# A change to a kernel

A Trainium2 kernel in raw Bass. Each change is traced through the code before it is run; then its result is given, and at the end why.

## The inputs

From the reference program:

~~~python
kernel_name = 'mk_adaln_d1_jaxref_r8_e9b776'
~~~

The reference program's inputs, by name, type and shape:

~~~text
L0_attn_x: float32 [4, 1024, 128]
L0_attn_W_up: float32 [128, 128]
L0_attn_W_v: float32 [128, 128]
L0_attn_W_proj: float32 [128, 128]
L0_attn_identity: float32 [128]
L0_attn_W_scan_raw: float32 [128, 128]
L0_ffn_gate_w: float32 [128, 8]
L0_ffn_w1: float32 [8, 128, 512]
L0_ffn_w2: float32 [8, 512, 128]
L0_c: float32 [4, 128]
L0_wmod: float32 [128, 768]
~~~

## The kernel

This version passes the check below. Parts that the changes do not touch are left out, as marked.

~~~python
from contextlib import ExitStack
import concourse.bass as bass
from concourse import mybir
F32 = mybir.dt.float32
I32 = mybir.dt.int32
ALU = mybir.AluOpType
ACT = mybir.ActivationFunctionType
AX = mybir.AxisListType.X
P = 128
LANES = 4
GROW, GROW_STEPS = (3.4445, -4.7750, 2.0315), 11
POLISH, POLISH_STEPS = (1.875, -1.25, 0.375), 3
POLAR_STEPS = GROW_STEPS + POLISH_STEPS
def adaln_block(nc, x, W_up, W_v, W_proj, identity, W_scan_raw, gate_w, w1, w2, c, wmod, out):
    B, T, C = x.shape
    E, _, F = w1.shape
    J = T // P
    HD = C // LANES
    KEYS = LANES - 1
    FC = F // P
    SCALE = float(HD) ** -0.5
    LEVELS = T.bit_length() - 1
    SPLIT = 2
    STEPS_BESIDE, STEPS_AFTER = 3, 2
    assert C == P and J == 8
    SLOTS = 2 * J
    PAIRS = B // 2
    BLOCKS = 2 * SLOTS + E - 1
    MOST = 2 * P * J // P
    CHUNK = 8
    CHUNKS = -(-BLOCKS // CHUNK)
    ZERO_ROWS = 13
    assert BLOCKS % ZERO_ROWS == 0
    order = [(b, n) for pair in range(0, B, 2) for n in range(LEVELS) for b in (pair, pair + 1)]
    SA, CA, GA, SB, CB, GB = range(6)
    with ExitStack() as ctx:
        def sb(name, shape, dt=F32):
            return ctx.enter_context(nc.sbuf_tensor(name, shape, dt))
        def ps(name, shape):
            return ctx.enter_context(nc.psum_tensor(name, shape, F32))
        def sem(name):
            return ctx.enter_context(nc.semaphore(name))
# ... lines 43 to 59 left out
        before = sb("before", [P, E, E])
# ... lines 61 to 69 left out
        q_sb = sb("q_sb", [P, B, J, C])
        v_sb = sb("v_sb", [P, B, J, C])
        left = sb("left", [P, 2, J, C])
# ... lines 73 to 80 left out
        score = sb("score", [P, 2, J, LANES, KEYS])
        low = sb("low", [P, 2, J, LANES])
        shifted = sb("shifted", [P, 2, J, LANES, LANES])
# ... lines 84 to 88 left out
        z_sq = both
        ms = sb("ms", [P, 2, J, LANES])
        arg = sb("arg", [P, 2, J, LANES])
        ln_arg = sb("ln_arg", [P, 2, J, LANES])
        guess = sb("guess", [P, 2, J, LANES])
        newton = sb("newton", [P, 2, J, LANES])
        root = sb("root", [P, 2, J, LANES])
# ... lines 96 to 127 left out
        row = sb("row", [P, PAIRS, 2, SLOTS], I32)
# ... lines 129 to 135 left out
        sorted_h = [nc.dram_tensor(f"sorted_h{i}", (BLOCKS * P, C), F32).ap() for i in range(PAIRS)]
        sorted_y = [nc.dram_tensor(f"sorted_y{i}", (BLOCKS * P, C), F32).ap() for i in range(PAIRS)]
# ... lines 138 to 157 left out
        hid_t_full, hid_t_ready, y_full, y_ready = (
            sem("hid_t_full"), sem("hid_t_ready"), sem("y_full"), sem("y_ready"))
        zeros_ready, zeroed = sem("zeros_ready"), sem("zeroed")
        rows_in, rows_out = [sem("rows_in0"), sem("rows_in1")], [sem("rows_out0"), sem("rows_out1")]
        scattered = [sem(f"scattered{i}") for i in range(PAIRS)]
        gathered = [sem(f"gathered{b}") for b in range(B)]
        centred_ready, sq_ready, var_ready, var_ln, var_exp, h_ready = (
            sem("centred_ready"), sem("sq_ready"), sem("var_ready"), sem("var_ln"), sem("var_exp"), sem("h_ready"))
        left_in = [sem("left_in0"), sem("left_in1")]
        keys_ready, both_ready, pool_prod, own_prod = (
            sem("keys_ready"), sem("both_ready"), sem("pool_prod"), sem("own_prod"))
        summed, terms_ready, pool_sum = sem("summed"), sem("terms_ready"), sem("pool_sum")
        shifted_ready, expo_ready, z_ready, zsq_ready = (
            sem("shifted_ready"), sem("expo_ready"), sem("z_ready"), sem("zsq_ready"))
        arg_ready, guess_ready, scaled_ready, state_ready = (
            sem("arg_ready"), sem("guess_ready"), sem("scaled_ready"), sem("state_ready"))
        qv_ready, lead_ready, route_exp, chosen_ready, place_ready = (
            sem("qv_ready"), sem("lead_ready"), sem("route_exp"), sem("chosen_ready"), sem("place_ready"))
        final_ready, stored = sem("final_ready"), sem("stored")
        dve_done, act_done, pool_done = sem("dve_done"), sem("act_done"), sem("pool_done")
        T_EARLY, V_EARLY = 3, 2
        t_use, v_use = {}, {}
        for b in range(B):
            t_use["h", b], t_use["v", b] = 2 * len(t_use) + T_EARLY, 2 * len(t_use) + T_EARLY + 2
            v_use["q", b] = len(v_use) + V_EARLY
        beside = {}
        def put(position, *item):
            beside.setdefault(position, []).append(item)
        for pair in range(PAIRS):
            b0, b1 = 2 * pair, 2 * pair + 1
# ... lines 188 to 200 left out
            put(at + 4, "gate", b0)
            put(at + 4, "inverse_root", b1)
            put(at + 4, "modulate", b1)
            put(at + 4, "rank", b0)
            put(at + 5, "route_exp", b0)
            put(at + 5, "gate", b1)
            put(at + 5, "weigh", b0)
            put(at + 5, "rank", b1)
            put(at + 6, "route_exp", b1)
            put(at + 6, "weigh", b1)
            put(at + 7, "count", pair)
            put(at + 7, "place", pair)
            for k in range(4):
                put(at + 7 + k, "scatter", pair, k)
            put(at + 12, "load", pair * CHUNKS)
            put(at + 12, "load", pair * CHUNKS + 1)
        steps = [(pair, i) for pair in range(PAIRS) for i in range(BLOCKS + 3)]
        last_stage = len(order) - 1
        position = 2 * LEVELS + 12
        for i in range(BLOCKS + 3):
            put(position, "step", 0, i)
            if i % (STEPS_BESIDE if position <= last_stage else STEPS_AFTER) == (
                    STEPS_BESIDE if position <= last_stage else STEPS_AFTER) - 1:
                position += 1
        last = 2 * LEVELS * PAIRS + 12
        for i in range(BLOCKS + 3):
            put(last, "step", 1, i)
        for pair in range(PAIRS):
            for b in (2 * pair, 2 * pair + 1):
                put(last + 1 + b, "gather", b)
                put(last + 1 + b, "final", b)
        positions = max(beside) + 1
        h_users = [(("h", b), ("q", b)) for b in range(B)]
        for n in range(positions):
            if n < len(order):
                t_use[order[n]], v_use[order[n]] = 2 * len(t_use) + T_EARLY, len(v_use) + V_EARLY
            for kind, *of in beside.get(n, ()):
                if kind == "proj":
                    t_use["qv", of[0]], v_use["proj", of[0]] = 2 * len(t_use) + T_EARLY, len(v_use) + V_EARLY
                    h_users.append((("qv", of[0]), ("proj", of[0])))
                if kind == "gate":
                    t_use["h2", of[0]], v_use["gate", of[0]] = 2 * len(t_use) + T_EARLY, len(v_use) + V_EARLY
                    h_users.append((("h2", of[0]), ("gate", of[0])))
                if kind == "count":
                    v_use["count", of[0]] = len(v_use) + V_EARLY
        def run_beside(n, does):
            for kind, *of in beside.get(n, ()):
                if kind in does:
                    does[kind](*of)
        def centre_step(b):
            return 3 * b if b else 0
        def variance_step(b):
            return 3 * b + 1 if b else 1
        def scale_step(b):
            return 3 * b + 2 if b else 2
        def transpose_step(b):
            return 3 * b + 4
        def left_dmas(level):
            return 3 if (1 << level) < J else 2
        def left_count(b, level):
            earlier = [n for (bb, n) in order[:order.index((b, level)) + 1] if bb % 2 == b % 2]
            return 16 * sum(left_dmas(n) for n in earlier)
        block = ctx.enter_context(nc.Block())
        @block.sync
        def _(sp):
            sp.dma_start(scan_raw[:], W_scan_raw).then_inc(polar_in, 16)
            sp.dma_start(wmod_sb, wmod).then_inc(mod_in, 16)
            for b in range(B):
                sp.dma_start(x_sb[:, b], x[b].rearrange("(p j) c -> p j c", j=J)).then_inc(x_in, 16)
            sp.dma_start(w1_sb[:], w1.rearrange("e c f -> c e f")).then_inc(experts_in, 16)
            sp.dma_start(w2_sb[:], w2.rearrange("e (k p) c -> p e k c", p=P)).then_inc(experts_in, 16)
            sp.wait_ge(zeros_ready, 1)
            for pair in range(PAIRS):
                for a in range(BLOCKS // ZERO_ROWS):
                    sp.dma_start(sorted_h[pair].rearrange("(p a) c -> p (a c)", p=P)
                                 [:, a * ZERO_ROWS * C:(a + 1) * ZERO_ROWS * C], zeros).then_inc(zeroed, 16)
            sp.wait_ge(ident_ready, 1)
            for n, (b, level) in enumerate(order):
                d = 1 << level
                if level == 0:
                    sp.wait_ge(v_free, v_use["q", b] + 1)
                    if b >= 2:
                        sp.wait_ge(state_ready, order.index((b - 2, LEVELS - 1)) + 1)
                else:
                    sp.wait_ge(state_ready, order.index((b, level - 1)) + 1)
                dst, src = left[:, b % 2], q_sb[:, b]
                if d < J:
                    sp.dma_start(dst[:, d:J], src[:, 0:J - d]).then_inc(left_in[b % 2], 16)
                    sp.dma_start(dst[1:P, 0:d], src[0:P - 1, J - d:J]).then_inc(left_in[b % 2], 16)
                    sp.dma_start(dst[0:1, 0:d], ident[0:1, 0:d]).then_inc(left_in[b % 2], 16)
                else:
                    a = d // J
                    sp.dma_start(dst[a:P], src[0:P - a]).then_inc(left_in[b % 2], 16)
                    sp.dma_start(dst[0:a], ident[0:a]).then_inc(left_in[b % 2], 16)
            for b in range(B):
                sp.wait_ge(final_ready, b + 1)
                sp.dma_start(out[b].rearrange("(p j) c -> p j c", j=J), x_sb[:, b]).then_inc(stored, 16)
            sp.wait_ge(stored, 16 * B)
        @block.gpsimd
        def _(pool):
            nc.gpsimd.memset(eye[:], 0.0).then_inc(pool_done, 1)
            nc.gpsimd.memset(before[:], 0.0).then_inc(pool_done, 1)
            pool.wait_ge(pool_done, 2)
            nc.gpsimd.affine_select(out=eye[:], in_=eye[:], compare_op=ALU.not_equal, fill=1.0, base=0,
                                    pattern=[[-1, P]], channel_multiplier=1).then_inc(consts, 1)
            nc.gpsimd.affine_select(out=before[:], in_=before[:], compare_op=ALU.is_ge, fill=1.0, base=0,
                                    pattern=[[-1, E], [1, E]], channel_multiplier=0).then_inc(consts, 1)
            nc.gpsimd.memset(zeros, 0.0).then_inc(zeros_ready, 1)
            nc.gpsimd.memset(upper[:], 0.0).then_inc(pool_done, 1)
            pool.wait_ge(pool_done, 3)
            nc.gpsimd.affine_select(out=upper[:], in_=upper[:], compare_op=ALU.is_ge, fill=1.0, base=0,
                                    pattern=[[-1, P]], channel_multiplier=1).then_inc(consts, 1)
            nc.gpsimd.iota(many_i[:], [[P, MOST]], base=0, channel_multiplier=0).then_inc(consts, 1)
            nc.gpsimd.iota(block_no_i[:], [[1, BLOCKS]], base=0, channel_multiplier=0).then_inc(consts, 1)
            pool.wait_ge(ident_in, 16)
            nc.gpsimd.tensor_copy(ident[:], ident_row[:].rearrange("p (j c) -> p j c", j=1)
                                  .to_broadcast([P // 2, J, C])).then_inc(ident_ready, 1)
            tt = nc.gpsimd.tensor_tensor
            def differences(n):
                b, level = order[n]
                if level == 0:
                    pool.wait_ge(v_free, v_use["q", b] + 1)
                else:
                    pool.wait_ge(state_ready, order.index((b, level - 1)) + 1)
                if n >= 1:
                    pool.wait_ge(own_prod, n)
                    pool.wait_ge(pool_prod, n)
                q4 = q_sb[:, b].rearrange("p j (l d) -> p j l d", l=LANES)
                tt(keys[:], q4[:, :, 1:LANES, :], q4[:, :, 0:1, :].to_broadcast([P, J, KEYS, HD]),
                   ALU.subtract).then_inc(keys_ready, 1)
            def products(n):
                b, level = order[n]
                s = b % 2
                pool.wait_ge(left_in[s], left_count(b, level))
                for half in range(2):
                    at = slice(half * J // 2, (half + 1) * J // 2)
                    tt(both[:, s, at], q_sb[:, b, at], left[:, s, at], ALU.add).then_inc(both_ready, 1)
                pool.wait_ge(keys_ready, n + 1)
                if n >= 1:
                    pool.wait_ge(summed, 2 * n)
                l4 = left[:, s].rearrange("p j (l d) -> p j l d", l=LANES)
                for l in range(SPLIT, LANES):
                    last = tt(prod[:, :, l], l4[:, :, l:l + 1, :].to_broadcast([P, J, KEYS, HD]), keys[:], ALU.mult)
                last.then_inc(pool_prod, 1)
            def add_terms(n):
                s = order[n][0] % 2
                pool.wait_ge(terms_ready, n + 1)
                tt(z[:, s].rearrange("p j (l d) -> p j l d", l=LANES), terms[:, :, :, 0], terms[:, :, :, 1],
                   ALU.add).then_inc(pool_sum, 1)
            def finish(n):
                b, level = order[n]
                s = b % 2
                pool.wait_ge(scaled_ready, n + 1)
                tt(q_sb[:, b], left[:, s], z[:, s], ALU.add).then_inc(state_ready, 1)
            def scatter(pair, part):
                if part == 0:
                    pool.wait_ge(place_ready, pair + 1)
                    pool.wait_ge(zeroed, 16 * PAIRS * (BLOCKS // ZERO_ROWS))
                for k in range(2):
                    for i in range(part * SLOTS // 4, (part + 1) * SLOTS // 4):
                        nc.gpsimd.indirect_dma_start(
                            out=sorted_h[pair], out_offset=bass.IndirectOffsetOnAxis(ap=row[:, pair, k, i:i + 1], axis=0),
                            in_=q_sb[:, 2 * pair + i // J, i % J, :], in_offset=None,
                            bounds_check=BLOCKS * P - 1).then_inc(scattered[pair], 16)
            def gather(b):
                pair = b // 2
                for a in range(2):
                    pool.wait_ge(rows_out[a], 16 * ((CHUNKS * (pair + 1) + 1 - a) // 2))
                for k, dst in ((0, v_sb), (1, q_sb)):
                    for j in range(J):
                        i = (b % 2) * J + j
                        nc.gpsimd.indirect_dma_start(
                            out=dst[:, b, j, :], out_offset=None, in_=sorted_y[pair],
                            in_offset=bass.IndirectOffsetOnAxis(ap=row[:, pair, k, i:i + 1], axis=0),
                            bounds_check=BLOCKS * P - 1).then_inc(gathered[b], 16)
            differences(0)
            products(0)
            differences(1)
            for n in range(positions):
                if n < len(order):
                    add_terms(n)
                    if n + 1 < len(order):
                        products(n + 1)
                    finish(n)
                    if n + 2 < len(order):
                        differences(n + 2)
                run_beside(n, {"scatter": scatter, "gather": gather})
        @block.scalar
        def _(act):
            act.dma_start(ct[:], c.rearrange("b c -> c b"), allow_slow_non_contiguous=True).then_inc(mod_in, 16)
            act.dma_start(w_raw[:, 0], W_up).then_inc(weights_in, 16)
            act.dma_start(w_raw[:, 1], W_v).then_inc(weights_in, 16)
            act.dma_start(w_raw[:, 2], W_proj).then_inc(weights_in, 16)
            act.dma_start(gate[:], gate_w).then_inc(weights_in, 16)
            act.dma_start(ident_row[:], identity.rearrange("(a c) -> a c", a=1)
                          .to_broadcast([P // 2, C])).then_inc(ident_in, 16)
            nc.scalar.preload_act_table_set("natural_log_exp_and_others")
            act.wait_ge(mod_in, 32)
            nc.scalar.activation(ct_e[:], ct[:], ACT.Exp, scale=-1.0).then_inc(silu_exp, 1)
            def modulation_out(b):
                area, full, free = ((ps_t, t_full, t_free), (ps_v, v_full, v_free))[b % 2]
                act.wait_ge(full, b // 2 + 1)
                nc.scalar.activation(mod[:, b].rearrange("p (a m) c -> p a (m c)", a=2),
                                     area[:].rearrange("p (a n) -> p a n", a=2)[:, :, 0:3 * C],
                                     ACT.Copy).then_inc(free, 1)
            def weights_out():
                act.wait_ge(t_full, 3)
                nc.scalar.activation(w_t[:], ps_t[:, 0:3 * P].rearrange("p (n c) -> p n c", n=3),
                                     ACT.Copy).then_inc(t_free, 1)
            def evacuate(dst, key, halves=(0, 1)):
                for half in halves:
                    at = slice(half * 512, (half + 1) * 512)
                    act.wait_ge(t_full, t_use[key] + half + 1)
                    nc.scalar.activation(dst[:, at], ps_t[:, at], ACT.Copy).then_inc(t_free, 1)
            def q_out(b):
                act.wait_ge(v_full, v_use["q", b] + 1)
                nc.scalar.activation(q_sb[:, b].rearrange("p j c -> p (j c)"), ps_v[:], ACT.Copy).then_inc(v_free, 1)
            def v_out(b):
                evacuate(v_sb[:, b].rearrange("p j c -> p (j c)"), ("v", b))
            def squares(k):
                act.wait_ge(centred_ready, k + 1)
                b = k % B
                nc.scalar.activation(q_sb[:, b], v_sb[:, b], ACT.Square, scale=float(C) ** -0.5).then_inc(sq_ready, 1)
            def inverse_root(k):
                act.wait_ge(var_ready, k + 1)
                b = k % B
                nc.scalar.activation(stat[:, b, 2], stat[:, b, 1], ACT.Ln).then_inc(var_ln, 1)
                act.wait_ge(var_ln, k + 1)
                nc.scalar.activation(stat[:, b, 3], stat[:, b, 2], ACT.Exp, scale=-0.5).then_inc(var_exp, 1)
# ... lines 430 to 460 left out
            def root_guess(n):
                s = order[n][0] % 2
                act.wait_ge(arg_ready, n + 1)
                nc.scalar.activation(ln_arg[:, s], arg[:, s], ACT.Ln).then_inc(act_done, 1)
                act.wait_ge(act_done, n + 2)
                nc.scalar.activation(guess[:, s], ln_arg[:, s], ACT.Exp, scale=-0.5).then_inc(guess_ready, 1)
            def square_out(n):
                s = order[n][0] % 2
                act.wait_ge(z_ready, n + 1)
                nc.scalar.activation(z_sq[:, s], z[:, s], ACT.Square, scale=float(HD) ** -0.5).then_inc(zsq_ready, 1)
            def transposed_out(use):
                at = [key for key, _ in h_users].index(use)
                act.wait_ge(v_full, v_use[h_users[at - 1][1]] + 1)
                evacuate(h_t, use)
            def proj(b):
                transposed_out(("qv", b))
                act.wait_ge(v_full, v_use["proj", b] + 1)
                nc.scalar.activation(v_sb[:, b].rearrange("p j c -> p (j c)"), ps_v[:], ACT.Copy).then_inc(v_free, 1)
            def gate_out(b):
                transposed_out(("h2", b))
                act.wait_ge(v_full, v_use["gate", b] + 1)
                nc.scalar.activation(logit[:, b % 2].rearrange("p j e -> p (j e)"), ps_v[:, 0:J * E],
                                     ACT.Copy).then_inc(v_free, 1)
            def exponentials(b):
                act.wait_ge(lead_ready, b + 1)
                nc.scalar.activation(route_e[:, b % 2], logit[:, b % 2], ACT.Exp).then_inc(route_exp, 1)
            def count(pair):
                act.wait_ge(v_full, v_use["count", pair] + 1)
                nc.scalar.activation(counts[:].rearrange("p a n -> p (a n)"), ps_v[:, 0:2 * E * SLOTS],
                                     ACT.Copy).then_inc(v_free, 1)
            def chunk(dram, q):
                first = (q % CHUNKS) * CHUNK
                n = min(CHUNK, BLOCKS - first)
                return (dram[q // CHUNKS][first * P:(first + n) * P].rearrange("(k p) c -> p k c", p=P),
                        rows_sb[:, q % 2, 0:n])
            def load(q):
                if q >= 2:
                    act.wait_ge(rows_out[q % 2], 16 * (q // 2))
                if q % CHUNKS < 2:
                    act.wait_ge(scattered[q // CHUNKS], 16 * 2 * SLOTS)
                src, dst = chunk(sorted_h, q)
                act.dma_start(dst, src).then_inc(rows_in[q % 2], 16)
            def store(q):
                dst, src = chunk(sorted_y, q)
                act.dma_start(dst, src).then_inc(rows_out[q % 2], 16)
            def expert_step(pair, i):
                g = pair * BLOCKS + i
# ... lines 508 to 534 left out
            for n in range(positions):
# ... lines 536 to 538 left out
                if n < len(order):
# ... lines 540 to 545 left out
                    if n >= 1:
                        root_guess(n - 1)
                    act.wait_ge(shifted_ready, n + 1)
                    nc.scalar.activation(expo[:, s], shifted[:, s], ACT.Exp, scale=SCALE).then_inc(expo_ready, 1)
                run_beside(n, {"proj": proj, "squares": lambda b: squares(B + b), "gate": gate_out,
                               "inverse_root": lambda b: inverse_root(B + b), "route_exp": exponentials,
# ... lines 552 to 555 left out
        def _(pe):
            def transposes(src, key, ready=None):
                pe.wait_ge(t_free, t_use[key])
                for half in range(2):
                    if ready is not None:
                        pe.wait_ge(*ready[half])
                    for j in range(half * J // 2, (half + 1) * J // 2):
                        last = nc.tensor.transpose(ps_t[:, j * P:(j + 1) * P], src[:, j], eye[:])
                    last.then_inc(t_full, 1)
            def products(src_t, rhs, key, width, t_key):
                pe.wait_ge(v_free, v_use[key])
                for j in range(J):
                    if j % (J // 2) == 0:
                        pe.wait_ge(t_free, t_use[t_key] + j // (J // 2) + 1)
                    last = nc.tensor.matmul(ps_v[:, j * width:(j + 1) * width], src_t[:, j * P:(j + 1) * P], rhs,
                                            start=True, stop=True)
                last.then_inc(v_full, 1)
            def modulation(b):
                area, full, free = ((ps_t, t_full, t_free), (ps_v, v_full, v_free))[b % 2]
                if b == 0:
                    pe.wait_ge(silu_ready, 1)
                if b >= 2:
                    pe.wait_ge(free, 1)
                for a in range(2):
                    last = nc.tensor.matmul(area[:, a * 512:a * 512 + 3 * C], ct_silu[:, b:b + 1].to_broadcast([P, P]),
                                            wmod_sb[:, a * 3 * C:(a + 1) * 3 * C], start=True, stop=True)
                last.then_inc(full, 1)
            def weights():
                pe.wait_ge(weights_in, 64)
                pe.wait_ge(t_free, 2)
                for n in range(3):
                    last = nc.tensor.transpose(ps_t[:, n * P:(n + 1) * P], w_raw[:, n], eye[:])
                last.then_inc(t_full, 1)
            def qv_piece(b, i):
                if i == 0:
                    pe.wait_ge(v_free, v_use["q", b])
                    pe.wait_ge(t_free, t_use["h", b] + 2)
                if i < 8:
                    area, full = (ps_v, v_full) if i < 4 else (ps_t, t_full)
                    for j in (2 * (i % 4), 2 * (i % 4) + 1):
                        last = nc.tensor.matmul(area[:, j * P:(j + 1) * P], h_t[:, j * P:(j + 1) * P], w_t[:, i // 4],
                                                start=True, stop=True)
                    if i == 3 or i >= 4 and i % 2:
                        last.then_inc(full, 1)
            def beside(k, gap):
                if gap == 2 and k < 2:
# ... lines 602 to 612 left out
            pe.wait_ge(polar_in, 16)
            nc.tensor.matmul(ps_h[:, 0, 0:P], scan_raw[:], scan_raw[:], start=True, stop=True).then_inc(gram_done, 1)
            pe.wait_ge(norm_sum, 1)
            pe.wait_ge(dve_const, 3)
            nc.tensor.matmul(ps_h[:, 1, 0:1], ones[:], norm_in[:], start=True, stop=True).then_inc(norm_total, 1)
            pe.wait_ge(consts, 2)
            nc.tensor.transpose(ps_h[:, 0, P:2 * P], scan_raw[:], eye[:]).then_inc(gram_done, 1)
            for k in range(POLAR_STEPS):
                pe.wait_ge(next_copied, k + 1)
                pe.wait_ge(next_t_copied, k + 1)
                nc.tensor.matmul(ps_h[:, 0, 0:P], polar[:, 0], polar[:, 0], start=True, stop=True).then_inc(gram_done, 1)
                beside(k, 0)
                pe.wait_ge(gram_copied, k + 1)
                nc.tensor.matmul(ps_h[:, 1, 0:P], gram[:], gram[:], start=True, stop=True).then_inc(square_done, 1)
                beside(k, 1)
                pe.wait_ge(poly_ready, k + 1)
                nc.tensor.matmul(ps_y[:, 0, 0:P], polar[:, 1], poly[:], start=True, stop=True)
                nc.tensor.matmul(ps_y[:, 1, 0:P], poly[:], polar[:, 1], start=True, stop=True).then_inc(next_done, 1)
                beside(k, 2)
            for gap in range(9):
                beside(POLAR_STEPS + gap // 3, gap % 3)
            pe.wait_ge(w_scan_ready, 1)
            def proj(b):
                pe.wait_ge(qv_ready, b + 1)
                transposes(q_sb[:, b], ("qv", b))
                products(h_t, w_t[:, 2], ("proj", b), C, ("qv", b))
            def gate_products(b):
                pe.wait_ge(h_ready, B + b + 1)
                transposes(q_sb[:, b], ("h2", b))
                products(h_t, gate[:], ("gate", b), E, ("h2", b))
            def count(pair):
                pe.wait_ge(chosen_ready, 2 * pair + 2)
                pe.wait_ge(v_free, v_use["count", pair])
                each = chosen[:].rearrange("p e i -> p (e i)")
                nc.tensor.matmul(ps_v[:, 0:E * SLOTS], upper[:], each, start=True, stop=True)
                nc.tensor.matmul(ps_v[:, E * SLOTS:2 * E * SLOTS], ones[:], each, start=True,
                                 stop=True).then_inc(v_full, 1)
            def expert(pair, i):
                return nc.tensor.value_load(expert_of[0:1, pair, i:i + 1], min_val=0, max_val=E - 1)
            def expert_step(pair, i):
# ... lines 653 to 664 left out
                if 0 <= i - 1 < BLOCKS:
# ... lines 666 to 669 left out
                    nc.tensor.matmul(ps_h[:, 0], rows_t[:, (g - 1) % 2], w1_sb[:, bass.ds(e, 1), :]
                                     .rearrange("p a f -> p (a f)"), start=True, stop=True).then_inc(hid_full, 1)
                if 0 <= i - 2 < BLOCKS:
                    pe.wait_ge(hid_ready, g - 1)
                    if g >= 3:
                        pe.wait_ge(hid_t_ready, g - 2)
                    for f in range(FC):
                        last = nc.tensor.transpose(ps_h[:, 1, f * P:(f + 1) * P], hid[:, g % 2, f * P:(f + 1) * P],
                                                   eye[:])
                    last.then_inc(hid_t_full, 1)
                if 0 <= i - 3 < BLOCKS:
                    e = expert(pair, i - 3)
# ... lines 682 to 684 left out
                    for f in range(FC):
                        last = nc.tensor.matmul(ps_y[:, 1, 0:C], hid_t[:, (g - 3) % 2, f],
                                                w2_sb[:, bass.ds(e, 1), f, :].rearrange("p a c -> p (a c)"),
                                                start=(f == 0), stop=(f == FC - 1))
                    last.then_inc(y_full, 1)
            for n in range(positions):
                if n < len(order):
# ... lines 692 to 696 left out
        def _(dve):
            count = [0]
            def step(ins):
                ins.then_inc(dve_done, 1)
                count[0] += 1
                return count[0]
            def after(n):
                dve.wait_ge(dve_done, n)
            tt, ts, stt = nc.vector.tensor_tensor, nc.vector.tensor_scalar, nc.vector.scalar_tensor_tensor
            nc.vector.memset(ones[:], 1.0).then_inc(dve_const, 1)
            for l in range(LANES):
                last = nc.vector.memset(lane_sq[:, :, l:l + 1], float((l + 1) ** 2))
            last.then_inc(dve_const, 1)
            dve.wait_ge(consts, 1)
            after(step(ts(eye_grow[:], eye[:], GROW[0], None, ALU.mult)))
            ts(eye_polish[:], eye[:], POLISH[0], None, ALU.mult).then_inc(dve_const, 1)
            nc.vector.memset(none[:], 0.0)
            nc.vector.memset(expert_end[:], 0.0)
# ... lines 715 to 724 left out
            dve.wait_ge(norm_total, 1)
            ts(norm_in[:], ps_h[:, 1, 0:1], 1e-18, None, ALU.max).then_inc(norm_total, 1)
            def rows(b, m):
                return mod[:, b, m:m + 1, :].to_broadcast([P, J, C])
            def per_token(a):
                return a.rearrange("p (j c) -> p j c", c=1).to_broadcast([P, J, C])
            def centre(k, b):
                n = step(nc.vector.tensor_reduce(stat[:, b, 0], x_sb[:, b], AX, ALU.add))
                after(n)
                stt(out=v_sb[:, b], in0=per_token(stat[:, b, 0]), scalar=-1.0 / C, in1=x_sb[:, b], op0=ALU.mult,
                    op1=ALU.add).then_inc(centred_ready, 1)
            def variance(k, b):
                dve.wait_ge(sq_ready, k + 1)
                n = step(nc.vector.tensor_reduce(stat[:, b, 4], q_sb[:, b], AX, ALU.add))
                after(n)
                ts(stat[:, b, 1], stat[:, b, 4], 1e-5, None, ALU.add).then_inc(var_ready, 1)
            def modulate(k, b, scale_row, shift_row):
                dve.wait_ge(var_exp, k + 1)
# ... lines 743 to 752 left out
                after(n)
                tt(q_sb[:, b], v_sb[:, b], rows(b, shift_row), ALU.add).then_inc(h_ready, 1)
            def scale_rows():
                for m in (CA, CB):
                    n = step(ts(mod[:, :, m], mod[:, :, m], 1.0, None, ALU.add))
                after(n)
            def gate_rows():
                for m in (GA, GB):
                    n = step(ts(sign, mod[:, :, m], 0.0, 2.0, ALU.is_ge, ALU.mult))
                    n = step(stt(out=size, in0=mod[:, :, m], scalar=-1.0, in1=mod[:, :, m], op0=ALU.mult, op1=ALU.max))
                    after(n)
                    n = step(ts(size, size, 0.25, None, ALU.max))
                    after(n)
                    n = step(stt(out=mod[:, :, m], in0=sign, scalar=-1.0, in1=size, op0=ALU.add, op1=ALU.mult))
                    after(n)
# ... lines 768 to 797 left out
            gate_rows()
            dve.wait_ge(zeroed, 16 * PAIRS * (BLOCKS // ZERO_ROWS))
            def scores(n):
                b, level = order[n]
                s = b % 2
                dve.wait_ge(keys_ready, n + 1)
                dve.wait_ge(left_in[s], left_count(b, level))
                l4 = left[:, s].rearrange("p j (l d) -> p j l d", l=LANES)
                for l in range(SPLIT):
                    last = tt(prod[:, :, l], l4[:, :, l:l + 1, :].to_broadcast([P, J, KEYS, HD]), keys[:], ALU.mult)
                last.then_inc(own_prod, 1)
            def join(n):
                s = order[n][0] % 2
                dve.wait_ge(pool_sum, n + 1)
                dve.wait_ge(v_free, v_use[order[n]] + 1)
                z4 = z[:, s].rearrange("p j (l d) -> p j l d", l=LANES)
                tt(z4, z4, terms[:, :, :, 2], ALU.add).then_inc(z_ready, 1)
            def sum_products(n, own):
                s = order[n][0] % 2
                dve.wait_ge(own_prod if own else pool_prod, n + 1)
                lanes = slice(0, SPLIT) if own else slice(SPLIT, LANES)
                nc.vector.tensor_reduce(score[:, s, :, lanes], prod[:, :, lanes], AX, ALU.add).then_inc(summed, 1)
            def soften(n):
                s = order[n][0] % 2
                dve.wait_ge(summed, 2 * n + 2)
                k = step(nc.vector.tensor_reduce(low[:, s], score[:, s], AX, ALU.max, negate=True))
                after(k)
                k = step(ts(shifted[:, s, :, :, 0], low[:, s], 0.0, None, ALU.min))
                after(k)
                tt(shifted[:, s, :, :, 1:], score[:, s], shifted[:, s, :, :, 0:1].to_broadcast([P, J, LANES, KEYS]),
                   ALU.add).then_inc(shifted_ready, 1)
            def mean_square(n):
                o = order[n][0] % 2
                dve.wait_ge(zsq_ready, n + 1)
                k = step(nc.vector.tensor_reduce(ms[:, o], z_sq[:, o].rearrange("p j (l d) -> p j l d", l=LANES),
                                                 AX, ALU.add))
                after(k)
                stt(out=arg[:, o], in0=ms[:, o], scalar=1e-8, in1=lane_sq[:], op0=ALU.add,
                    op1=ALU.mult).then_inc(arg_ready, 1)
            def normalise(n):
                s = order[n][0] % 2
                dve.wait_ge(guess_ready, n + 1)
                k = step(tt(newton[:, s], guess[:, s], guess[:, s], ALU.mult))
                after(k)
                k = step(stt(out=newton[:, s], in0=newton[:, s], scalar=-0.5, in1=arg[:, s], op0=ALU.mult, op1=ALU.mult))
                after(k)
                k = step(stt(out=root[:, s], in0=newton[:, s], scalar=1.5, in1=guess[:, s], op0=ALU.add, op1=ALU.mult))
                after(k)
                z4 = z[:, s].rearrange("p j (l d) -> p j l d", l=LANES)
                tt(z4, z4, root[:, s].rearrange("p j (l d) -> p j l d", d=1).to_broadcast([P, J, LANES, HD]),
                   ALU.mult).then_inc(scaled_ready, 1)
            def mix(n):
                b, level = order[n]
                s = b % 2
                dve.wait_ge(expo_ready, n + 1)
                k = step(nc.vector.tensor_reduce(total[:, s], expo[:, s], AX, ALU.add))
                after(k)
                k = step(nc.vector.reciprocal(recip[:, s], total[:, s]))
                after(k)
                k = step(tt(att[:, s], expo[:, s, :, :, 1:], recip[:, s].rearrange("p j (l m) -> p j l m", m=1)
                            .to_broadcast([P, J, LANES, KEYS]), ALU.mult))
                after(k)
                dve.wait_ge(v_full, v_use[b, level] + 1)
                v4 = ps_v[:].rearrange("p (j m d) -> p j m d", m=LANES, d=HD)
                for m in range(KEYS):
                    last = tt(terms[:, :, :, m], att[:, s, :, :, m:m + 1].to_broadcast([P, J, LANES, HD]),
                              v4[:, :, 1 + m:2 + m].to_broadcast([P, J, LANES, HD]), ALU.mult)
                    if m == 1:
                        last.then_inc(terms_ready, 1)
                after(step(last))
                tt(terms[:, :, :, 2], terms[:, :, :, 2], v4[:, :, 0:1].to_broadcast([P, J, LANES, HD]),
                   ALU.add).then_inc(v_free, 1)
            def qv(b):
                dve.wait_ge(state_ready, order.index((b, LEVELS - 1)) + 1)
                tt(q_sb[:, b], q_sb[:, b], v_sb[:, b], ALU.mult).then_inc(qv_ready, 1)
            def residual(b):
                dve.wait_ge(v_free, v_use["proj", b] + 1)
                k = step(tt(v_sb[:, b], v_sb[:, b], rows(b, GA), ALU.mult))
                after(k)
                k = step(tt(x_sb[:, b], x_sb[:, b], v_sb[:, b], ALU.add))
                after(k)
                centre(B + b, b)
# ... lines 880 to 917 left out
            def place_rows(pair):
# ... lines 919 to 957 left out
                after(k)
                nc.vector.tensor_copy(row[:, pair], row_f[:]).then_inc(place_ready, 1)
            def final(b):
                dve.wait_ge(gathered[b], 16 * 2 * J)
                step(tt(v_sb[:, b], v_sb[:, b], per_token(weight[:, b, 0]), ALU.mult))
                k = step(tt(q_sb[:, b], q_sb[:, b], per_token(weight[:, b, 1]), ALU.mult))
                after(k)
                k = step(tt(v_sb[:, b], v_sb[:, b], q_sb[:, b], ALU.add))
                after(k)
                k = step(tt(v_sb[:, b], v_sb[:, b], rows(b, GB), ALU.mult))
                after(k)
                tt(x_sb[:, b], v_sb[:, b], x_sb[:, b], ALU.add).then_inc(final_ready, 1)
            for n in range(positions):
                if n < len(order):
                    scores(n)
                if 1 <= n <= len(order):
                    mean_square(n - 1)
                if n < len(order):
                    sum_products(n, own=True)
                if 1 <= n <= len(order):
                    normalise(n - 1)
                if n < len(order):
                    sum_products(n, own=False)
                    soften(n)
                    mix(n)
                    join(n)
                run_beside(n, {"qv": qv, "residual": residual, "variance": lambda b: variance(B + b, b),
                               "modulate": lambda b: modulate(B + b, b, CB, SB), "rank": rank_experts,
                               "weigh": weigh, "place": place_rows, "final": final})
_INS = ['L0_attn_x', 'L0_attn_W_up', 'L0_attn_W_v', 'L0_attn_W_proj', 'L0_attn_identity', 'L0_attn_W_scan_raw',
        'L0_ffn_gate_w', 'L0_ffn_w1', 'L0_ffn_w2', 'L0_c', 'L0_wmod']
_OUTS = [((4, 1024, 128), 'float32')]
def kernel(**inputs):
    import numpy as _np
    import concourse.bacc as _bacc
    from concourse import mybir as _mybir
# ... lines 994 to 996 left out
    for name in _INS:
        a = _np.ascontiguousarray(inputs[name])
        arrays[f"in_{name}_dram"] = a
        args.append(nc.dram_tensor(f"in_{name}_dram", a.shape, _mybir.dt.from_np(a.dtype), kind="ExternalInput").ap())
    for i, (shape, dtype) in enumerate(_OUTS):
        dt = _mybir.dt.from_np(_np.dtype(dtype))
        args.append(nc.dram_tensor(f"out_{i}_dram", shape, dt, kind="ExternalOutput").ap())
# ... lines 1004 to 1008 left out
~~~

## The check

Each version is built for the chip and then run in the instruction-level simulator with its race detector on. The run must end, and the outputs must be finite and agree with the reference within bounds. A version can fail by a data race, a semaphore race, a deadlock, NaN or inf, wrong values, a read of memory that it has not written, or a refusal by the build. The simulator fills memory that was never written with NaN and refuses most reads of bytes that still belong to an earlier tile.

## Change 1, to the kernel above

~~~diff
--- before.py
+++ after.py
@@ -22,6 +22,7 @@
     LEVELS = T.bit_length() - 1
     SPLIT = 2
     STEPS_BESIDE, STEPS_AFTER = 3, 2
+    SCATTERS = 4
     assert C == P and J == 8
     SLOTS = 2 * J
     PAIRS = B // 2
@@ -169,8 +170,8 @@
         summed, terms_ready, pool_sum = sem("summed"), sem("terms_ready"), sem("pool_sum")
         shifted_ready, expo_ready, z_ready, zsq_ready = (
             sem("shifted_ready"), sem("expo_ready"), sem("z_ready"), sem("zsq_ready"))
-        arg_ready, guess_ready, scaled_ready, state_ready = (
-            sem("arg_ready"), sem("guess_ready"), sem("scaled_ready"), sem("state_ready"))
+        arg_ready, guess_ready, scaled_ready, half_ready, state_ready = (
+            sem("arg_ready"), sem("guess_ready"), sem("scaled_ready"), sem("half_ready"), sem("state_ready"))
         qv_ready, lead_ready, route_exp, chosen_ready, place_ready = (
             sem("qv_ready"), sem("lead_ready"), sem("route_exp"), sem("chosen_ready"), sem("place_ready"))
         final_ready, stored = sem("final_ready"), sem("stored")
@@ -210,19 +211,26 @@
             put(at + 6, "weigh", b1)
             put(at + 7, "count", pair)
             put(at + 7, "place", pair)
-            for k in range(4):
-                put(at + 7 + k, "scatter", pair, k)
-            put(at + 12, "load", pair * CHUNKS)
-            put(at + 12, "load", pair * CHUNKS + 1)
-        steps = [(pair, i) for pair in range(PAIRS) for i in range(BLOCKS + 3)]
+            if pair < PAIRS - 1:
+                first = range(0, 2 * SLOTS, SCATTERS)
+                for k, i in enumerate(first):
+                    put(at + 8 + k, "scatter_early", pair, i, min(i + 2, 2 * SLOTS))
+                    put(at + 8 + k, "scatter", pair, i + 2, min(i + SCATTERS, 2 * SLOTS))
+                load_at = at + 8 + len(first) + 1
+            else:
+                put(at + 7, "scatter", pair, 0, 2 * SLOTS)
+                load_at = at + 8
+            put(load_at, "load", pair * CHUNKS)
+            put(load_at, "load", pair * CHUNKS + 1)
+            if pair == 0:
+                position = load_at
         last_stage = len(order) - 1
-        position = 2 * LEVELS + 12
         for i in range(BLOCKS + 3):
             put(position, "step", 0, i)
             if i % (STEPS_BESIDE if position <= last_stage else STEPS_AFTER) == (
                     STEPS_BESIDE if position <= last_stage else STEPS_AFTER) - 1:
                 position += 1
-        last = 2 * LEVELS * PAIRS + 12
+        last = load_at
         for i in range(BLOCKS + 3):
             put(last, "step", 1, i)
         for pair in range(PAIRS):
@@ -256,7 +264,7 @@
         def transpose_step(b):
             return 3 * b + 4
         def left_dmas(level):
-            return 3 if (1 << level) < J else 2
+            return 4 if (1 << level) < J // 2 else 3
         def left_count(b, level):
             earlier = [n for (bb, n) in order[:order.index((b, level)) + 1] if bb % 2 == b % 2]
             return 16 * sum(left_dmas(n) for n in earlier)
@@ -282,15 +290,22 @@
                     if b >= 2:
                         sp.wait_ge(state_ready, order.index((b - 2, LEVELS - 1)) + 1)
                 else:
+                    sp.wait_ge(half_ready, order.index((b, level - 1)) + 1)
+                dst, src, mid = left[:, b % 2], q_sb[:, b], J // 2
+                if d < J:
+                    sp.dma_start(dst[:, d:d + mid], src[:, 0:mid]).then_inc(left_in[b % 2], 16)
+                else:
+                    a = d // J
+                    sp.dma_start(dst[a:P, 0:mid], src[0:P - a, 0:mid]).then_inc(left_in[b % 2], 16)
+                if level > 0:
                     sp.wait_ge(state_ready, order.index((b, level - 1)) + 1)
-                dst, src = left[:, b % 2], q_sb[:, b]
                 if d < J:
-                    sp.dma_start(dst[:, d:J], src[:, 0:J - d]).then_inc(left_in[b % 2], 16)
                     sp.dma_start(dst[1:P, 0:d], src[0:P - 1, J - d:J]).then_inc(left_in[b % 2], 16)
+                    if d < mid:
+                        sp.dma_start(dst[:, d + mid:J], src[:, mid:J - d]).then_inc(left_in[b % 2], 16)
                     sp.dma_start(dst[0:1, 0:d], ident[0:1, 0:d]).then_inc(left_in[b % 2], 16)
                 else:
-                    a = d // J
-                    sp.dma_start(dst[a:P], src[0:P - a]).then_inc(left_in[b % 2], 16)
+                    sp.dma_start(dst[a:P, mid:J], src[0:P - a, mid:J]).then_inc(left_in[b % 2], 16)
                     sp.dma_start(dst[0:a], ident[0:a]).then_inc(left_in[b % 2], 16)
             for b in range(B):
                 sp.wait_ge(final_ready, b + 1)
@@ -351,17 +366,19 @@
                 b, level = order[n]
                 s = b % 2
                 pool.wait_ge(scaled_ready, n + 1)
-                tt(q_sb[:, b], left[:, s], z[:, s], ALU.add).then_inc(state_ready, 1)
-            def scatter(pair, part):
-                if part == 0:
+                for half, ready in ((0, half_ready), (1, state_ready)):
+                    at = slice(half * J // 2, (half + 1) * J // 2)
+                    tt(q_sb[:, b, at], left[:, s, at], z[:, s, at], ALU.add).then_inc(ready, 1)
+            def scatter(pair, start, end):
+                if start == 0:
                     pool.wait_ge(place_ready, pair + 1)
                     pool.wait_ge(zeroed, 16 * PAIRS * (BLOCKS // ZERO_ROWS))
-                for k in range(2):
-                    for i in range(part * SLOTS // 4, (part + 1) * SLOTS // 4):
-                        nc.gpsimd.indirect_dma_start(
-                            out=sorted_h[pair], out_offset=bass.IndirectOffsetOnAxis(ap=row[:, pair, k, i:i + 1], axis=0),
-                            in_=q_sb[:, 2 * pair + i // J, i % J, :], in_offset=None,
-                            bounds_check=BLOCKS * P - 1).then_inc(scattered[pair], 16)
+                for n in range(start, end):
+                    k, i = divmod(n, SLOTS)
+                    nc.gpsimd.indirect_dma_start(
+                        out=sorted_h[pair], out_offset=bass.IndirectOffsetOnAxis(ap=row[:, pair, k, i:i + 1], axis=0),
+                        in_=q_sb[:, 2 * pair + i // J, i % J, :], in_offset=None,
+                        bounds_check=BLOCKS * P - 1).then_inc(scattered[pair], 16)
             def gather(b):
                 pair = b // 2
                 for a in range(2):
@@ -381,6 +398,7 @@
                     add_terms(n)
                     if n + 1 < len(order):
                         products(n + 1)
+                    run_beside(n, {"scatter_early": scatter})
                     finish(n)
                     if n + 2 < len(order):
                         differences(n + 2)
@@ -817,35 +835,44 @@
                 dve.wait_ge(own_prod if own else pool_prod, n + 1)
                 lanes = slice(0, SPLIT) if own else slice(SPLIT, LANES)
                 nc.vector.tensor_reduce(score[:, s, :, lanes], prod[:, :, lanes], AX, ALU.add).then_inc(summed, 1)
-            def soften(n):
-                s = order[n][0] % 2
-                dve.wait_ge(summed, 2 * n + 2)
-                k = step(nc.vector.tensor_reduce(low[:, s], score[:, s], AX, ALU.max, negate=True))
-                after(k)
-                k = step(ts(shifted[:, s, :, :, 0], low[:, s], 0.0, None, ALU.min))
-                after(k)
-                tt(shifted[:, s, :, :, 1:], score[:, s], shifted[:, s, :, :, 0:1].to_broadcast([P, J, LANES, KEYS]),
-                   ALU.add).then_inc(shifted_ready, 1)
             def mean_square(n):
                 o = order[n][0] % 2
                 dve.wait_ge(zsq_ready, n + 1)
-                k = step(nc.vector.tensor_reduce(ms[:, o], z_sq[:, o].rearrange("p j (l d) -> p j l d", l=LANES),
-                                                 AX, ALU.add))
+                return step(nc.vector.tensor_reduce(ms[:, o], z_sq[:, o].rearrange("p j (l d) -> p j l d", l=LANES),
+                                                    AX, ALU.add))
+            def root_argument(n, k):
+                o = order[n][0] % 2
                 after(k)
                 stt(out=arg[:, o], in0=ms[:, o], scalar=1e-8, in1=lane_sq[:], op0=ALU.add,
                     op1=ALU.mult).then_inc(arg_ready, 1)
-            def normalise(n):
-                s = order[n][0] % 2
-                dve.wait_ge(guess_ready, n + 1)
-                k = step(tt(newton[:, s], guess[:, s], guess[:, s], ALU.mult))
-                after(k)
-                k = step(stt(out=newton[:, s], in0=newton[:, s], scalar=-0.5, in1=arg[:, s], op0=ALU.mult, op1=ALU.mult))
-                after(k)
-                k = step(stt(out=root[:, s], in0=newton[:, s], scalar=1.5, in1=guess[:, s], op0=ALU.add, op1=ALU.mult))
-                after(k)
-                z4 = z[:, s].rearrange("p j (l d) -> p j l d", l=LANES)
-                tt(z4, z4, root[:, s].rearrange("p j (l d) -> p j l d", d=1).to_broadcast([P, J, LANES, HD]),
-                   ALU.mult).then_inc(scaled_ready, 1)
+            def softmax_norm(n, m):
+                if n is not None:
+                    s = order[n][0] % 2
+                    dve.wait_ge(summed, 2 * n + 2)
+                    k = step(nc.vector.tensor_reduce(low[:, s], score[:, s], AX, ALU.max, negate=True))
+                if m is not None:
+                    o = order[m][0] % 2
+                    dve.wait_ge(guess_ready, m + 1)
+                    i = step(tt(newton[:, o], guess[:, o], guess[:, o], ALU.mult))
+                if n is not None:
+                    after(k)
+                    k = step(ts(shifted[:, s, :, :, 0], low[:, s], 0.0, None, ALU.min))
+                if m is not None:
+                    after(i)
+                    i = step(stt(out=newton[:, o], in0=newton[:, o], scalar=-0.5, in1=arg[:, o], op0=ALU.mult,
+                                 op1=ALU.mult))
+                if n is not None:
+                    after(k)
+                    tt(shifted[:, s, :, :, 1:], score[:, s], shifted[:, s, :, :, 0:1]
+                       .to_broadcast([P, J, LANES, KEYS]), ALU.add).then_inc(shifted_ready, 1)
+                if m is not None:
+                    after(i)
+                    i = step(stt(out=root[:, o], in0=newton[:, o], scalar=1.5, in1=guess[:, o], op0=ALU.add,
+                                 op1=ALU.mult))
+                    after(i)
+                    z4 = z[:, o].rearrange("p j (l d) -> p j l d", l=LANES)
+                    tt(z4, z4, root[:, o].rearrange("p j (l d) -> p j l d", d=1).to_broadcast([P, J, LANES, HD]),
+                       ALU.mult).then_inc(scaled_ready, 1)
             def mix(n):
                 b, level = order[n]
                 s = b % 2
@@ -971,14 +998,16 @@
                 if n < len(order):
                     scores(n)
                 if 1 <= n <= len(order):
-                    mean_square(n - 1)
+                    k = mean_square(n - 1)
                 if n < len(order):
                     sum_products(n, own=True)
                 if 1 <= n <= len(order):
-                    normalise(n - 1)
+                    root_argument(n - 1, k)
                 if n < len(order):
                     sum_products(n, own=False)
-                    soften(n)
+                if n <= len(order):
+                    softmax_norm(n if n < len(order) else None, n - 1 if n >= 1 else None)
+                if n < len(order):
                     mix(n)
                     join(n)
                 run_beside(n, {"qv": qv, "residual": residual, "variance": lambda b: variance(B + b, b),
~~~

### Trace

**Step 1. The diff in order.**
- `SCATTERS = 4` is a new constant.
- `half_ready` is a new semaphore.
- Placement: pair 0 scatters move to `at + 8 + k`, as "scatter_early" and "scatter" items. Pair 1 scatters move to `at + 7`. Loads move to `load_at`; `position` and `last` follow `load_at`.
- `left_dmas` now gives 4 or 3.
- The sync queue splits the copy from `q_sb` to `left`. The first piece waits on `half_ready`, the rest on `state_ready`.
- `finish` becomes two adds over slots 0:4 and 4:8 of `q_sb`, `left` and `z`.
- `scatter` takes `start, end`; "scatter_early" runs before `finish`.
- On the vector queue, `soften` and `normalise` merge into `softmax_norm`. `mean_square` is split, with `root_argument` later.

**Step 2. Do the DMA counts match `left_dmas`?**
- d=1: `[1:5]`, `[1:P,0:1]`, `[5:8]` and the identity piece make 4.
- d=2: `[2:6]`, `[0:2]`, `[6:8]` and identity make 4.
- d=4: `[4:8]`, `[0:4]` and identity make 3, since `if d < mid` is false.
- d=8 up to 512: two row pieces and `dst[0:a]` make 3.

`return 4 if (1 << level) < J // 2 else 3` agrees with each. The pieces cover every slot once and are disjoint.

**Step 3. Can a `left_in` wait be met by a later level's increments?** The next level of the same b starts after `half_ready` of that b. That increment follows `scaled_ready`, which the vector queue gives after `scores(n)` waited on `left_in`. The Pool's `products(n)` also waited earlier on its own queue. Each wait is for the full total issued so far, so the totals hold.

**Step 4. Is `q_sb` safe under the early copy?** The first piece reads `src[:, 0:mid]`, slots 0:4. These were written by the add that carries `half_ready`. The second add writes only slots 4:8. The count is `order.index((b, level - 1)) + 1`, and `finish` increments `half_ready` once per n in order. The source side is ordered.

**Step 5. Is the destination `left` safe under the early copy?** The order begins (0,0), (1,0), (0,1), (1,1). In `finish(0)`, b=0, s=0:
- the first add reads `left[:, 0, 0:4]` and increments `half_ready` to 1;
- the second add reads `left[:, 0, 4:8]` and increments `state_ready` to 1.

The sync queue at n=2, level 1, d=2 runs `sp.wait_ge(half_ready, order.index((b, level - 1)) + 1)`, a wait for 1. It then issues `sp.dma_start(dst[:, d:d + mid], src[:, 0:mid])`, which writes `left[:, 0, 2:6]`. Slots 4 and 5 are still an input of the second add. The line that used to order this, the wait on `state_ready`, now stands after the DMA.

Does another wait cover it? The sync queue's earlier entry is level 0 of b=1, waiting on `v_free` and, only for b >= 2, on `state_ready` of another batch. Neither orders the second add of `finish(0)`. Nothing does: the read and the DMA write are unordered.

**Step 6. Other levels.** At level 2, d=4, the early piece writes `left[:, s, 4:8]`, exactly the half the second add reads: the same conflict, wholly overlapping. At d >= 8 it writes `dst[a:P, 0:mid]`, slots 0:4, which the first add has finished reading, so a middle trip (d=32, a=4) and the last (d=512, a=64) are clean. The conflict recurs for each b at levels 1 and 2.

**Step 7. The merged vector code.** n=0 calls `softmax_norm(0, None)`. A middle n=20 calls `softmax_norm(20, 19)`. n=40 calls `softmax_norm(None, 39)`. `k` and `i` are counts from `step`, and each dependent op has an `after` on its producer. The scalar queue does `root_guess(n - 1)` before waiting on `shifted_ready` n+1, and `guess_ready` m+1 comes from that call, whose `arg_ready` is given earlier by `root_argument`. No cycle arises there. The extra argument `k` of `root_argument` is set under the same `1 <= n <= len(order)`.

**Step 8. Early scatters.** `range(0, 32, 4)` gives 8 entries. Each puts 2 + 2 DMAs, 32 in all, matching `16 * 2 * SLOTS`. `divmod(n, SLOTS)` gives k in 0..1 and i in 0..15. The wait on `place_ready` at `at + 8` sits after `add_terms` there, whose `terms_ready` the vector queue gives after its placement at `at + 7`. The scatter wait does not block it.

**Step 9. Where do the expert steps land?** The definition of `at` is left out. The old `position = 2 * LEVELS + 12` and `last = 2 * LEVELS * PAIRS + 12` stood one position after the loads at `at + 12`, so `at` is 19 and 39 with LEVELS = 10. `BLOCKS = 31 + E` must divide by 13. With E = 8, BLOCKS = 39, CHUNKS = 5 and there are 42 steps.
- Pair 0 `load_at` = 19 + 8 + 8 + 1 = 36.
- Positions 36, 37, 38, 39 take steps 0..11, then two per position from 40: steps 40 and 41 are at 54.
- Pair 1 `load_at` = 47, so `last` = 47.

The old schedule ended pair 0 at 48 and began pair 1 at 52. Now pair 1 starts while pair 0 has steps left.

**Step 10. Does that block?** At position 48 the scalar queue meets `load(5)`: `act.wait_ge(rows_out[q % 2], 16 * (q // 2))`, a wait for 32 on `rows_out[1]`, meaning stores 1 and 3. Store 3 covers blocks 24..31. Only steps 0..25 precede position 47, and `store` is a DMA of the same scalar queue. The call of `store` lies in the left-out part of `expert_step`, but a chunk cannot sensibly be stored before its blocks are computed. `load(6)` would similarly need stores 0, 2 and 4. This queue would wait on work it issues later. The finding leans on E = 8 and an unseen body.

**Step 11. Weighing.** Two faults stand. The unordered write into `left[:, 0, 2:6]` against the Pool's read of `left[:, 0, 4:8]` is fully printed. It is met at the third entry of `order`, and no schedule provides an ordering. The blocked scalar queue comes much later, at position 47. The forecast is that the race detector reports the early copy into `left` first, with the hang as the second candidate.

Verdict before the run: it fails with a data race (chance of passing: 4 in 100).

### Result

The version failed with a data race.

~~~text
RaceCondition: Single-core race (core 0)
WRITE(left) without proper synchronization with prior op READ(left) which is Pool instruction #28, but this WRITE is only synchronized with Pool instructions through #27. The current op is SDMA packets on HWDGE queue of SP (qSPDynamicHW) engines 0,1,2,3,4,5,6,7,8,9,10,11,12,13,14,15 (#22 on engine 0).
Prior Instruction I-327 :  PL TensorTensor out=[dt.float32@q_sb_set+512:[[4096, 128], [1, 512]]] in=[dt.float32@left_set+512:[[2048, 128], [1, 512]], dt.float32@z_set+512:[[2048, 128], [1, 512]]] op=AluOpType.add  update:S[state_ready]++1
Current Instruction I-79 :  SP DMACopy wait:S[half_ready]>=1 out=[dt.float32@left_set+256:[[2048, 128], [1, 512]]] in=[dt.float32@q_sb_set:[[4096, 128], [1, 512]]] queue=qSPDynamicHW mode=Copy oob_is_err=True cce_op=AluOpType.bypass single_packet=False ant_dge_precooked=False  update:S[left_in0]+=16
~~~

## Trying a fix

Step 5 found it: I-79 waits half_ready>=1 and writes left+256, slots 2:6, while I-327 still reads left+512, slots 4:8. Early pieces must stay below `mid`; step 6's d=4 is mended likewise. Step 10's likely stall needs pair 1's loads after pair 0's steps.

~~~diff
--- before.py
+++ after.py
@@ -221,7 +221,7 @@
                 put(at + 7, "scatter", pair, 0, 2 * SLOTS)
                 load_at = at + 8
-            put(load_at, "load", pair * CHUNKS)
-            put(load_at, "load", pair * CHUNKS + 1)
             if pair == 0:
+                put(load_at, "load", 0)
+                put(load_at, "load", 1)
                 position = load_at
         last_stage = len(order) - 1
@@ -231,5 +231,7 @@
                     STEPS_BESIDE if position <= last_stage else STEPS_AFTER) - 1:
                 position += 1
-        last = load_at
+        last = max(load_at, position)
+        for q in (CHUNKS, CHUNKS + 1):
+            put(last, "load", q)
         for i in range(BLOCKS + 3):
             put(last, "step", 1, i)
@@ -293,7 +295,7 @@
                     sp.wait_ge(half_ready, order.index((b, level - 1)) + 1)
                 dst, src, mid = left[:, b % 2], q_sb[:, b], J // 2
-                if d < J:
-                    sp.dma_start(dst[:, d:d + mid], src[:, 0:mid]).then_inc(left_in[b % 2], 16)
-                else:
+                if d < mid:
+                    sp.dma_start(dst[:, d:mid], src[:, 0:mid - d]).then_inc(left_in[b % 2], 16)
+                elif d >= J:
                     a = d // J
                     sp.dma_start(dst[a:P, 0:mid], src[0:P - a, 0:mid]).then_inc(left_in[b % 2], 16)
@@ -302,6 +304,5 @@
                 if d < J:
                     sp.dma_start(dst[1:P, 0:d], src[0:P - 1, J - d:J]).then_inc(left_in[b % 2], 16)
-                    if d < mid:
-                        sp.dma_start(dst[:, d + mid:J], src[:, mid:J - d]).then_inc(left_in[b % 2], 16)
+                    sp.dma_start(dst[:, mid:J], src[:, mid - d:J - d]).then_inc(left_in[b % 2], 16)
                     sp.dma_start(dst[0:1, 0:d], ident[0:1, 0:d]).then_inc(left_in[b % 2], 16)
                 else:
~~~

At d=1 and d=2 the early piece ends at slot 4; at d=4 nothing is early. The late piece fills 4:8, so the counts stay 4, 4 and 3. With E = 8, position ends at 55, so pair 1's loads and steps follow pair 0's last steps at 54, and the gathers follow those. The left-out expert body and the scheduling of its loads remain the risk, but both printed faults are closed, so a pass is likely. Chance of passing: 87 in 100.

The patched version passed the check.

The run confirms that the patched program passes; it was not run on a chip. Bounding the early piece below `mid` cures the race. It gives up the early copy at d=4 and half of it at d=2. The schedule hunk moves pair 1's loads and steps from 47 to 55, by the inferred `at` and E = 8. It guesses at the left-out `expert_step`, and no run tested it alone, so "both printed faults are closed" says too much: the stall was never run.

## Why change 1 failed

Of an engine's own compute, a semaphore increment on a compute instruction orders a DMA that waits for it only after the instructions up to the one that carries it. `half_ready` therefore frees only the slots of `left` that the first add reads, 0:4, whatever the source of the copy. Before the change one add carried `state_ready`, so the wait for it covered every slot of `left`.

A chip may be exposed too. By the Trainium skill's DMA page, HWDGE sends its first byte after about 0.6 µs. At the GPSIMD page's 2.6 cycles per element, 512 elements take about 1.1 µs. At d=4 all four slots are overwritten, so changed `left` values could enter the state; at d=2 the shared slots 4 and 5 are the first 256 elements, read in about 0.55 µs, so the margin there is close. Corruption on a chip was not run.

The trace in hindsight. The forecast was right, and step 5 decided it. Step 6 holds on recount: d=4 overlaps fully, and d >= 8 is clean on the destination side. The patched version keeps that d >= 8 copy as it was.

Steps 9 and 10 rest on an inferred `at`, E = 8 and the unseen body of `expert_step`. Recounted, steps 0..25 come before position 47, while `load(5)` needs stores 1 and 3. That hang was not run, since the race came first, and the patched version moved pair 1's loads before it could show.

To carry over. When a whole-tile update is split in halves with an early semaphore, check, for each shift distance, the early DMA's destination against what the second half still reads or writes, and not only its source against what the second half still writes.
